# A change to a kernel

A Trainium2 kernel in raw Bass. Each change is traced through the code before it is run; then its result is given, and at the end why.

## The inputs

From the reference program:

~~~python
kernel_name = 'mk_cond_seq_d4_seqx_r8_4a6dd3'
~~~

The reference program's inputs, by name, type and shape:

~~~text
x: float32 [32, 32, 144]
cond_1152: float32 [32, 144]
L0_cond_qkv_w: float32 [144, 432]
L0_cond_qkv_b: float32 [432]
L0_cond_proj_w: float32 [144, 144]
L0_cond_proj_b: float32 [144]
L0_cond_fc1_w: float32 [144, 576]
L0_cond_fc1_b: float32 [576]
L0_cond_fc2_w: float32 [576, 144]
L0_cond_fc2_b: float32 [144]
L0_cond_ada_w: float32 [144, 864]
L0_cond_ada_b: float32 [864]
L1_cond_w_qkv: float32 [144, 432]
L1_cond_b_qkv: float32 [432]
L1_cond_w_proj: float32 [144, 144]
L1_cond_b_proj: float32 [144]
L1_cond_qn_g: float32 [9]
L1_cond_qn_b: float32 [9]
L1_cond_kn_g: float32 [9]
L1_cond_kn_b: float32 [9]
L1_cond_w1: float32 [144, 576]
L1_cond_b1: float32 [576]
L1_cond_w2: float32 [576, 144]
L1_cond_b2: float32 [144]
L1_cond_w_ada: float32 [144, 864]
L1_cond_b_ada: float32 [864]
L2_cond_P: float32 [144, 64]
L2_cond_W: float32 [2016, 144]
L2_cond_b: float32 [2016]
L3_cond_W_qkv: float32 [144, 432]
L3_cond_b_qkv: float32 [432]
L3_cond_W_proj: float32 [144, 144]
L3_cond_b_proj: float32 [144]
L3_cond_W_fc1: float32 [144, 576]
L3_cond_b_fc1: float32 [576]
L3_cond_W_fc2: float32 [576, 144]
L3_cond_b_fc2: float32 [144]
L3_cond_W_ada: float32 [144, 864]
L3_cond_b_ada: float32 [864]
~~~

## The kernel

This version passes the check below. Parts that the changes do not touch are left out, as marked.

~~~python
from contextlib import ExitStack
from math import factorial
import numpy as np
import concourse.bass as bass
from concourse import mybir
F32 = mybir.dt.float32
ALU = mybir.AluOpType
ACT = mybir.ActivationFunctionType
AX = mybir.AxisListType
P = 128
SEQ, TOK, D = 32, 32, 144
T = SEQ * TOK // P
B = P // TOK
C = D // 2
HEADS, DH = 16, 9
HC = HEADS // 2
QKV = 3 * D
VW = DH + 1
G4 = 4
MLP = 4 * D
MC = 5
HT = T // 2
HTOK = HT * P
R = 64
PAIRS = SEQ // 2
SQUARINGS = 5
# ... lines 27 to 34 stand in the diff
    with ExitStack() as ctx:
        def sb(name, shape):
            return ctx.enter_context(nc.sbuf_tensor(name, shape, F32))
        def sem(name):
            return ctx.enter_context(nc.semaphore(name))
        ps = ctx.enter_context(nc.psum_tensor("ps", [P, 8, 512], F32))
# ... lines 41 to 60 left out
        rstd = sb("rstd", [P, T])
        veps = sb("veps", [P, T])
# ... lines 63 to 71 stand in the diff
        kscale = sb("kscale", [C, HC])
# ... lines 73 to 78 stand in the diff
        W = sb("W", [R, R])
        M = sb("M", [R, R])
# ... lines 81 to 84 left out
        dg = sb("dg", [R, 4])
# ... lines 86 to 89 left out
        U = sb("U", [C, 2, 2, R])
        sgn = sb("sgn", [P, R])
        EG = sb("EG", [P, 2, PAIRS, R])
        A, A2 = EG[:, 0], EG[:, 1]
        A3 = sb("A3", [P, PAIRS, R])
        EF = sb("EF", [P, 2, PAIRS, R])
        pol = EF[:, 1]
# ... lines 97 to 111 left out
        o_dram = nc.dram_tensor("o_scratch", (SEQ, HEADS, TOK, DH), F32, kind="Internal").ap()
        v_dram = nc.dram_tensor("v_scratch", (R, SEQ, R), F32, kind="Internal").ap()
# ... lines 114 to 120 stand in the diff
        gseq_ps, gseq_sb, gate_ps, gate_sb = sem("gseq_ps"), sem("gseq_sb"), sem("gate_ps"), sem("gate_sb")
        v_ps, v_sb = sem("v_ps"), sem("v_sb")
        dve = sem("dve")
        act_own = sem("act_own")
        pool_own = sem("pool_own")
        gram_ps, w_ready, bc_ps, m_ready = sem("gram_ps"), sem("w_ready"), sem("bc_ps"), sem("m_ready")
        lit_in, lit_ps, lit_sb, ut_ps, ut_ready, u_ps, u_sb = (
            sem(s) for s in ("lit_in", "lit_ps", "lit_sb", "ut_ps", "ut_ready", "u_ps", "u_sb"))
        diag_ready, isd_ready = sem("diag_ready"), sem("isd_ready")
        a_ready, ex_ps, ex_act, ex_dve = sem("a_ready"), sem("ex_ps"), sem("ex_act"), sem("ex_dve")
        stats_ready, rstd_ready, xn_ready = sem("stats_ready"), sem("rstd_ready"), sem("xn_ready")
        xnT_ps, mod_done = sem("xnT_ps"), sem("mod_done")
        qkv_ps, qkv_sb = sem("qkv_ps"), sem("qkv_sb")
        qk_xc, qk_sq, qk_ss, qk_rstd, qk_norm = (sem(s) for s in ("qk_xc", "qk_sq", "qk_ss", "qk_rstd", "qk_norm"))
        v_spread = sem("v_spread")
        qkT_ps, q_sb, k_sb, k_act, k_dve = sem("qkT_ps"), sem("q_sb"), sem("k_sb"), sem("k_act"), sem("k_dve")
        s_ps, max_done, sub_done, exp_done = sem("s_ps"), sem("max_done"), sem("sub_done"), sem("exp_done")
        pT_ps, pT_sb, o_ps, o_sb = sem("pT_ps"), sem("pT_sb"), sem("o_ps"), sem("o_sb")
        oT_ps, oT_sb, pr_ps, gated1, x_mid = sem("oT_ps"), sem("oT_sb"), sem("pr_ps"), sem("gated1"), sem("x_mid")
        qk_prod, heads_out, o_stored = sem("qk_prod"), sem("heads_out"), sem("o_stored")
        o_back = [sem("o_back0"), sem("o_back1")]
        h_ps, gelu_done, m_ps, gated2, x_end = sem("h_ps"), sem("gelu_done"), sem("m_ps"), sem("gated2"), sem("x_end")
        xT_ps, xT_sb, z_ps, z_sb, y_ps, y_sb, d_ps, x_rot = (
            sem(s) for s in ("xT_ps", "xT_sb", "z_ps", "z_sb", "y_ps", "y_sb", "d_ps", "x_rot"))
# ... lines 145 to 151 stand in the diff
        EX0, EX1 = (3, 4), (5, 6)
        K_ACT = 3
# ... lines 154 to 157 left out
        def _(sp):
            sp.dma_start(cT[:], cond_t).then_inc(ld_cond, 16)
            sp.dma_start(ident[:], eye).then_inc(ld_id, 16)
            sp.dma_start(neg_below[:], below).then_inc(ld_id, 16)
            sp.dma_start(adaw[:, 0], ada_w[0]).then_inc(ld_ada[0], 16)
# ... lines 163 to 179 left out
            for p in range(2):
                sp.dma_start(EG[R * p:R * p + R, 1], v_dram[:, p:SEQ:2, :]).then_inc(ld_v, 16)
            for t in range(T):
                sp.wait_ge(heads_out, t + 1)
                for b in range(B):
                    sp.dma_start(o_dram[B * t + b].rearrange("h t d -> t h d"),
                                 o_heads[TOK * b:TOK * b + TOK, t % 2].rearrange("p (h d) -> p h d", h=HEADS)
                                 ).then_inc(o_stored, 16)
                sp.wait_ge(o_stored, 16 * B * (t + 1))
                if t >= 2:
                    sp.wait_ge(oT_ps, t - 1)
# ... lines 191 to 198 stand in the diff
                sp.dma_start(out.rearrange("(t p) f -> p t f", p=P)[:, HT * h:HT * h + HT],
                             x[:, HT * h:HT * h + HT]).then_inc(stored, 16)
# ... lines 201 to 210 stand in the diff
                mm = pe.matmul(ps[0:R, 7, 0:R], Pm[:, kc, :], Pm[:, kc, :], start=kc == 0, stop=kc == 1)
            mm.then_inc(gram_ps, 1)
            def bcast_row(src, k):
                pe.matmul(ps[0:R, 7, 0:R], ident[0:R, k:k + 1].to_broadcast([R, R]), src[:, :],
# ... lines 215 to 234 left out
            def chain(steps):
                first, chain_at[0] = chain_at[0], min(chain_at[0] + steps, CHAIN)
                for j in range(first, chain_at[0]):
                    chain_step(j)
            def modulation(n):
# ... lines 240 to 242 left out
                w = adaw[:, n % 2]
                for i, kind in enumerate((0, 1, 3, 4)):
# ... lines 245 to 257 stand in the diff
                if i >= 3:
                    pe.wait_ge(gate_sb, i - 2)
# ... lines 260 to 262 left out
            def rotation_generators():
                pe.wait_ge(ld_rot, 16)
                for r in range(2):
                    for kc in range(2):
                        k = C + 1 - kc
                        for q in range(B):
                            col = (r * B + q) * 512
# ... lines 270 to 276 stand in the diff
                            m = (first ^ p) * 8 + i
# ... lines 278 to 286 stand in the diff
                return lambda row, m: buf[row, i, m, :]
            def expm(e):
                if e == 0:
                    pe.wait_ge(gate_sb, NB * T)
# ... lines 291 to 319 stand in the diff
                    pe.wait_ge(mod_done, 2 * i + h - 1)
                if i == 1:
                    pe.wait_ge(ex_act, 2 + SQUARINGS)
                    pe.wait_ge(sub_done, T)
                for t in range(HT * h, HT * h + HT):
                    for c in range(2):
                        mm = pe.transpose(ps[0:C, 2 * h + c, (t % HT) * P:(t % HT + 1) * P],
                                          xn[:, t, c * C:(c + 1) * C], ident[:, :])
                mm.then_inc(xnT_ps, 1)
            def rotate():
                pe.wait_ge(u_sb, 1)
                for h in range(2):
# ... lines 332 to 345 left out
                    for i in range(HT * B // 2):
                        for p in range(2):
                            b = HT * B * h + 2 * i + p
                            row = slice(R * p, R * p + R)
# ... lines 350 to 354 left out
                    for t in range(HT * h, HT * h + HT):
                        if t >= 2:
                            pe.wait_ge(x_rot, t - 1)
                        pe.matmul(ps[:, 6 + t % 2, 0:D], xn_y[0:R, (t % HT) * P:(t % HT + 1) * P], UT[:, :],
                                  start=True, stop=True).then_inc(d_ps, 1)
            for n in range(NB):
                s = n % 2
                if n == 0:
                    chain(CH_START)
                    pe.wait_ge(silu_done, 1)
# ... lines 365 to 374 stand in the diff
                    elif n >= 1:
                        pe.wait_ge(gelu_done, 2 * MC * n)
                        pe.wait_ge(gated2, T * n)
                        if n == 2:
                            pe.wait_ge(x_rot, T)
                    elif t == 1:
                        pe.wait_ge(gseq_sb, 1)
                    chunked(ps[:, 4 + t % 3, 0:QKV], lambda kc, k: xmT[0:k, kc, t * P:(t + 1) * P],
                            lambda kc, k: wq[0:k, s, kc, :]).then_inc(qkv_ps, 1)
# ... lines 384 to 396 left out
                def sum_products(t):
                    pe.wait_ge(qk_prod, t + 1)
                    if t < 2:
                        pe.wait_ge(v_sb, 2)
                    else:
                        pe.wait_ge(sub_done, t - 1)
                    for d in range(DH):
# ... lines 404 to 411 stand in the diff
                    if n == 1:
                        pe.wait_ge(qk_norm, p // 2 + 1)
# ... lines 414 to 442 left out
                def values(t):
# ... lines 444 to 455 left out
                def o_transpose(t):
                    if n == 0:
                        pe.wait_ge(o_back[t % 2], 16 * (t // 2 + 1))
                    else:
                        pe.wait_ge(o_sb, T * na + t + 1)
                    if n or t:
                        pe.wait_ge(gated1, T * n + t)
                    for c in range(2):
                        mm = pe.transpose(ps[0:C, O_BANK[n], c * P:(c + 1) * P], o[:, t % 2, c * C:(c + 1) * C], ident[:, :])
                    mm.then_inc(oT_ps, 1)
                def project(t):
                    pe.wait_ge(oT_sb, T * n + t + 1)
                    if t == 0:
# ... lines 469 to 487 stand in the diff
                        project(st - 4)
# ... lines 489 to 492 left out
                    chain(1)
                    if 0 <= st - 1 < T:
                        probs_transpose(st - 1)
                    if 0 <= st - 2 < T:
                        values(st - 2)
# ... lines 498 to 513 stand in the diff
                        pe.wait_ge(gated2, T * n + t - 1)
                    else:
                        pe.wait_ge(gated1, T * (n + 1))
                    for m in range(MC):
                        rows = P if m < MC - 1 else R + 1
                        mm = pe.matmul(ps[:, FC2_BANK[t % 2], 0:D], hT[0:rows, m, t * P:(t + 1) * P], w2[0:rows, s, m, :],
# ... lines 520 to 527 stand in the diff
                    fc2(t)
        @block.vector
        def _(v):
            own = [0]
            def link(ins):
                own[0] += 1
                ins.then_inc(dve, 1)
                v.wait_ge(dve, own[0])
# ... lines 536 to 541 stand in the diff
                src = ps[0:C, 6, 0:8 * SEQ].rearrange("p (k m) -> p k m", k=4)
                dst = mod[:, n].rearrange("p k c b -> p k (c b)")
                v.tensor_copy(dst[:, 0:4:2], src[:, 0:4:2])
                v.tensor_scalar(dst[:, 1:4:2], src[:, 1:4:2], 1.0, None, ALU.add).then_inc(ada_sb, 1)
# ... lines 546 to 592 left out
            def chain(steps):
                first, chain_at[0] = chain_at[0], min(chain_at[0] + steps, CHAIN)
                for j in range(first, chain_at[0]):
                    chain_step(j)
# ... lines 597 to 602 left out
            def add_eye(buf, c):
                for p in range(2):
                    ins = v.scalar_tensor_tensor(out=buf[R * p:R * p + R], in0=eye_p[p], scalar=c,
                                                 in1=buf[R * p:R * p + R], op0=ALU.mult, op1=ALU.add)
                return ins
            def expm(e):
                if e == 1:
                    v.wait_ge(ex_act, 1)
                    link(v.tensor_scalar(pol, A2, cf[8], None, ALU.mult))
                    link(v.scalar_tensor_tensor(out=pol, in0=A, scalar=cf[7], in1=pol, op0=ALU.mult, op1=ALU.add))
                    add_eye(pol, cf[6]).then_inc(ex_dve, 1)
                elif e == 2:
                    link(v.tensor_scalar(EF[:, 0], A2, cf[5], None, ALU.mult))
                    link(v.scalar_tensor_tensor(out=EF[:, 0], in0=A, scalar=cf[4], in1=EF[:, 0], op0=ALU.mult, op1=ALU.add))
                    link(add_eye(EF[:, 0], cf[3]))
                    v.wait_ge(ex_ps, 3)
                    v.scalar_tensor_tensor(out=halves(pol), in0=pair_banks(EX0), scalar=-1.0, in1=halves(EF[:, 0]),
                                           op0=ALU.mult, op1=ALU.add).then_inc(ex_dve, 1)
                elif e == 3:
                    v.wait_ge(ex_dve, 2)
                    link(v.scalar_tensor_tensor(out=EF[:, 0], in0=A2, scalar=cf[2], in1=A, op0=ALU.mult, op1=ALU.add))
                    link(add_eye(EF[:, 0], 1.0))
                    v.wait_ge(ex_ps, 4)
                    v.scalar_tensor_tensor(out=halves(EF[:, 0]), in0=pair_banks(EX1), scalar=-1.0, in1=halves(EF[:, 0]),
                                           op0=ALU.mult, op1=ALU.add).then_inc(ex_dve, 1)
                elif e == EXPM - 1:
                    v.wait_ge(ex_ps, 5 + 2 * SQUARINGS - 1)
                    link(v.tensor_copy(halves(A3[:]), pair_banks(EX0)))
                    add_eye(A3, -1.0).then_inc(ex_dve, 1)
            def ln_stats(i, h):
# ... lines 633 to 639 stand in the diff
                    v.wait_ge(x_mid, T * (i // 2) + HT * (h + 1))
                for t in range(HT * h, HT * h + HT):
                    ins = v.bn_stats(bn[:, t, :], x[:, t, :])
                link(ins)
                for t in range(HT * h, HT * h + HT):
                    ins = v.bn_aggr(mv[:, t, :], bn[:, t, :])
                ins.then_inc(stats_ready, 1)
            def ln_apply(i, h):
                v.wait_ge(rstd_ready, 2 * i + h + 1)
                if i >= 1:
                    v.wait_ge(xnT_ps, 2 * i + h - 1)
                for t in range(HT * h, HT * h + HT):
                    ins = v.tensor_scalar(xn[:, t, :], x[:, t, :], mv[:, t, 0:1], rstd[:, t:t + 1],
                                          ALU.subtract, ALU.mult)
                ins.then_inc(xn_ready, 1)
            def modulate(i, h):
                n, k = i // 2, 2 * (i % 2)
                if i == 0:
                    v.wait_ge(ada_sb, 1)
                v.wait_ge(xnT_ps, 2 * i + h + 1)
                b0 = HT * B * h
                dst = xmT[0:C, :, HTOK * h:HTOK * (h + 1)].rearrange("p c (b t) -> p c b t", t=TOK)
                scale = mod[:, n, k + 1, :, b0:b0 + HT * B].unsqueeze(3).to_broadcast([C, 2, HT * B, TOK])
                shift = mod[:, n, k, :, b0:b0 + HT * B].unsqueeze(3).to_broadcast([C, 2, HT * B, TOK])
                link(v.tensor_tensor(dst, ps[0:C, 2 * h:2 * h + 2, :].rearrange("p c (b t) -> p c b t", t=TOK),
                                     scale, ALU.mult))
                v.tensor_tensor(dst, dst, shift, ALU.add).then_inc(mod_done, 1)
            for n in range(NB):
                if n == 0:
                    v.wait_ge(gram_ps, 1)
                    v.tensor_copy(W[:], ps[0:R, 7, 0:R]).then_inc(w_ready, 1)
                    v.wait_ge(ld_id, 32)
                    chain(CH_START)
                    modulation(0)
                if n == 2:
# ... lines 675 to 686 stand in the diff
                    v.tensor_scalar(kscale[:], kmask[:], gb[:, 2:3], None, ALU.mult)
                    v.tensor_scalar(kbias[:], kmask[:], gb[:, 3:4], None, ALU.mult)
                    modulation(1)
                    modulation(2)
                    chain(CH_SPREAD)
                    v.wait_ge(ld_v, 32)
                    v.tensor_tensor(A, A2, sgn[:].unsqueeze(1).to_broadcast([P, PAIRS, R]), ALU.mult).then_inc(a_ready, 1)
                    v.wait_ge(a_ready, 1)
                if n == 1:
                    for h in range(2):
# ... lines 697 to 702 left out
                        link(v.tensor_reduce(by_head(qk_sum), qk, AX.X, ALU.add))
                        link(v.tensor_scalar(qk_mean[:], qk_sum[:], 1.0 / DH, None, ALU.mult))
                        v.tensor_tensor(qk, qk, over_head(qk_mean), ALU.subtract).then_inc(qk_xc, 1)
                        v.wait_ge(qk_sq, h + 1)
# ... lines 707 to 712 stand in the diff
                na = n - 1
                def spread_keys(p):
# ... lines 715 to 717 left out
                    for j in range(K_ACT, HC):
                        dst = kexp[0:C, p % 2, :, :, j, :]
                        src = kT[:].rearrange("p (c b t) -> p c b t", c=2, t=TOK)
                        if n == 1:
                            ins = v.tensor_scalar(dst, src, kscale[:, j:j + 1], kbias[:, j:j + 1], ALU.mult, ALU.add)
                        else:
                            ins = v.tensor_scalar(dst, src, kmask[:, j:j + 1], None, ALU.mult)
# ... lines 725 to 728 left out
                def shift_scores(t):
                    v.wait_ge(s_ps, T * n + t + 1)
                    s = by_head(ps[:, t % 2, :])
                    v.tensor_reduce(rowmax[:, t % 2, :], s, AX.X, ALU.max).then_inc(max_done, 1)
                    v.wait_ge(max_done, T * n + t + 1)
                    if na >= 0 and (na or t >= 2):
                        v.wait_ge(pT_ps, T * na + t - 1)
                    v.tensor_tensor(by_head(probs[:, t % 2, :]), s,
                                    rowmax[:, t % 2, :].unsqueeze(2).to_broadcast([P, HEADS, keys]),
                                    ALU.subtract).then_inc(sub_done, 1)
                def normalise(t):
# ... lines 740 to 744 left out
                    v.tensor_tensor(o[:, t % 2, :].rearrange("p (h d) -> p h d", h=HEADS), acc[:, :, 0:DH],
                                    rinv[:, t % 2, :].unsqueeze(2).to_broadcast([P, HEADS, DH]),
                                    ALU.mult).then_inc(o_sb, 1)
                def weigh_heads(t):
                    pr = by_head(probs[:, t % 2, :])
                    values = qkv[:, t, 2 * D:].rearrange("p (k d) -> p d k", k=HEADS)
                    v.wait_ge(exp_done, t + 1)
# ... lines 752 to 767 stand in the diff
                        v.wait_ge(gate_sb, T * NB)
                    if t >= 4:
                        v.wait_ge(x_mid, T * n + t - 3)
                    elif n:
                        v.wait_ge(x_end, T * n)
                    v.tensor_tensor(delta[:, t % 4, :], ps[:, O_BANK[n], 0:D], gates[:, n, t, 0, :],
                                    ALU.mult).then_inc(gated1, 1)
                def gate2(t):
# ... lines 776 to 778 left out
                    else:
# ... lines 780 to 798 stand in the diff
                    if 0 <= st - 4 < T:
                        gate1(st - 4)
                    if st < T:
                        shift_scores(st)
                    chain(1)
                    if st < T and st % 2 == 0 and st // 2 + 1 < T // 2:
                        spread_keys(st // 2 + 1)
# ... lines 806 to 833 stand in the diff
                if n == 2:
# ... lines 835 to 837 left out
            def pair_banks(banks):
# ... lines 839 to 841 left out
            def expm(e):
                if e == 0:
                    a.wait_ge(ex_ps, 1)
                    a.mul(halves(A2), pair_banks(EX0), -1.0).then_inc(ex_act, 1)
                elif e == 1:
                    a.wait_ge(ex_ps, 2)
                    a.copy(halves(A3[:]), pair_banks(EX1)).then_inc(ex_act, 1)
                elif e == 4:
                    a.wait_ge(ex_ps, 5)
                    a.copy(halves(EF[:, 1]), pair_banks(EX0)).then_inc(ex_act, 1)
                elif 5 <= e < EXPM - 1:
                    i = e - 5
                    dst = EG if i % 2 == 0 else EF
                    a.wait_ge(ex_ps, 5 + 2 * i + 1)
                    a.copy(halves(dst[:, 0]), pair_banks(EX0))
                    a.wait_ge(ex_ps, 5 + 2 * i + 2)
                    a.copy(halves(dst[:, 1]), pair_banks(EX1)).then_inc(ex_act, 1)
            for n in range(NB):
                if n == 2:
                    for h in range(2):
# ... lines 862 to 868 left out
                        ydst = xn_y[0:R].rearrange("p (i q t) -> p i q t", q=2, t=TOK)
# ... lines 870 to 875 stand in the diff
                        a.wait_ge(v_spread, 2)
                    a.copy(qkv[:, t, :], ps[:, 4 + t % 3, 0:QKV]).then_inc(qkv_sb, 1)
                    if n == 1 and t % HT == HT - 1:
# ... lines 879 to 888 stand in the diff
                        a.wait_ge(v_ps, r + 1)
# ... lines 890 to 897 left out
                def spread(p, part):
                    if part == 0:
                        a.wait_ge(qkT_ps, 4 * na + p + 1)
                        dst = qT[:, :, 2 * p * P:2 * (p + 1) * P]
                        src = ps[0:C, 4, :].rearrange("p (c t) -> p c t", c=2)
# ... lines 903 to 913 left out
                    for j in (range(0, 1) if part == 0 else range(1, K_ACT)):
                        dst = kexp[0:C, p % 2, :, :, j, :]
                        src = kT[:].rearrange("p (c b t) -> p c b t", c=2, t=TOK)
                        if n == 1:
                            ins = a.activation(dst, src, ACT.Identity, bias=kbias[:, j:j + 1], scale=kscale[:, j:j + 1])
                        else:
                            ins = a.activation(dst, src, ACT.Copy, scale=kmask[:, j:j + 1])
# ... lines 921 to 931 left out
                def o_out(t):
                    a.wait_ge(oT_ps, T * n + t + 1)
                    if n or t >= 2:
                        a.wait_ge(pr_ps, T * n + t - 1)
                    a.copy(oT[0:C, t % 2], ps[0:C, O_BANK[n], 0:2 * P].rearrange("p (c t) -> p c t", c=2)).then_inc(oT_sb, 1)
# ... lines 937 to 949 stand in the diff
                    if 0 <= st - 1 < T:
# ... lines 951 to 955 left out
                for i in range(2 * MC):
                    h, m = divmod(i, MC)
                    a.wait_ge(h_ps, 2 * MC * n + i + 1)
# ... lines 959 to 964 left out
        def _(g):
            own = [0]
            def link(ins):
# ... lines 968 to 973 stand in the diff
                g.wait_ge(gated, T * n + t + 1)
                g.tensor_tensor(x[:, t, :], x[:, t, :], delta[:, t % 4, :], ALU.add).then_inc(done, 1)
            def ln_rstd(i, h):
                t = slice(HT * h, HT * h + HT)
                g.wait_ge(stats_ready, 2 * i + h + 1)
# ... lines 979 to 990 stand in the diff
                            g.wait_ge(s_ps, t - 1)
                        q_, k_ = (qkv[:, t, i * D:(i + 1) * D].rearrange("p (h d) -> p d h", h=HEADS) for i in range(2))
                        g.tensor_tensor(prod_slot[t % 2].rearrange("p (d h k) -> p d h k", d=DH, h=HEADS),
                                        q_.unsqueeze(3).to_broadcast([P, DH, HEADS, HEADS]),
                                        k_.unsqueeze(2).to_broadcast([P, DH, HEADS, HEADS]),
                                        ALU.mult).then_inc(qk_prod, 1)
                        if t >= 6:
                            add_delta(n, t - 6, gated1, x_mid)
                    g.wait_ge(st_v, 16 * 2 * B)
                    g.wait_ge(gate_ps, T * NB)
                    link(g.memset(vexp[:], 0.0))
# ... lines 1002 to 1017 stand in the diff
                    for b in range(B):
                        for q in range(G4):
                            src = qkv[TOK * b:TOK * b + TOK, HT * h:HT * h + HT, 2 * D:].rearrange(
                                "p t (g s d) -> p t g s d", g=4, s=G4)[:, :, :, q, :]
                            dst = vexp[TOK * q:TOK * q + TOK].rearrange(
# ... lines 1023 to 1034 stand in the diff
    o[0:C, 0], o[0:C, 1], o[C, 0] = w[0:C], w[C:D], b
    return o
# ... lines 1037 to 1061 left out
    scale = 2.0 ** -SQUARINGS
# ... lines 1063 to 1083 left out
~~~

## The check

Each version is built for the chip and then run in the instruction-level simulator with its race detector on. The run must end, and the outputs must be finite and agree with the reference within bounds. A version can fail by a data race, a semaphore race, a deadlock, NaN or inf, wrong values, a read of memory that it has not written, or a refusal by the build. The simulator fills memory that was never written with NaN and refuses most reads of bytes that still belong to an earlier tile.

## Change 1, to the kernel above

~~~diff
--- before.py
+++ after.py
@@ -27,8 +27,8 @@
 EPS, QK_EPS = 1e-6, 1e-5
 NB = 3
 CHAIN = 2 * R + 3
-CH_START, CH_QKV, CH_SPREAD, CH_SUM, CH_EXPM = 3, 2, 12, 3, 2
-ISD_TILE = 4
+CH_START, CH_QKV, CH_SPREAD, CH_SUM, CH_EXPM = 3, 2, 12, 4, 4
+ISD_TILE = (R - CH_START - CH_QKV * 4 - CH_SPREAD) // (CH_SUM + CH_EXPM) + 1
 EXPM = 5 + SQUARINGS
 def fused_blocks(nc, x_in, cond_t, ada_w, qkv_w, proj_w, fc1_w, fc2_w, qk_gb, rot_w, p_in, pt_in,
                  eye, head_mask, below, seq_mask, skew, out):
@@ -63,9 +63,9 @@
         qk_sum = sb("qk_sum", [P, 4 * 2 * HEADS])
         qk_mean = sb("qk_mean", [P, 4 * 2 * HEADS])
         qk_rs = sb("qk_rs", [P, 4 * 2 * HEADS])
-        wq = sb("wq", [C + 1, 2, 2, QKV])
-        wp = sb("wp", [C + 1, 2, 2, D])
-        w1 = sb("w1", [C + 1, 2, 2, MLP])
+        wq = sb("wq", [P, 2, 2, QKV])
+        wp = sb("wp", [P, 2, 2, D])
+        w1 = sb("w1", [P, 2, 2, MLP])
         w2 = sb("w2", [P, 2, MC, D])
         ident = sb("ident", [P, P])
         kmask = sb("kmask", [C, HC])
@@ -73,6 +73,7 @@
         kbias = sb("kbias", [C, HC])
         gb = sb("gb", [C, 4])
         half_neg = sb("half_neg", [P, 1])
+        qk_eps = sb("qk_eps", [P, 1])
         cT = sb("cT", [C, 2, SEQ])
         sT = sb("sT", [P, 2, SEQ])
         neg_below = sb("neg_below", [R, R])
@@ -114,7 +115,7 @@
         ld_const, ld_cond, ld_x, ld_p = sem("ld_const"), sem("ld_cond"), sem("ld_x"), sem("ld_p")
         ld_ada = [sem(f"ld_ada{n}") for n in range(NB)]
         ld_rot, ld_v, st_v = sem("ld_rot"), sem("ld_v"), sem("st_v")
-        ld_id = sem("ld_id")
+        ld_id, pads_set = sem("ld_id"), sem("pads_set")
         ld_wq = [sem(f"ld_wq{n}") for n in range(NB)]
         ld_w = [sem(f"ld_w{n}") for n in range(NB)]
         silu_done, ones_set, ada_ps, ada_sb = sem("silu_done"), sem("ones_set"), sem("ada_ps"), sem("ada_sb")
@@ -145,7 +146,6 @@
         stored = sem("stored")
         LNS = 2 * NB
         ATT = T + 4
-        ATT0 = T + 5
         FC2_BANK = (6, 3)
         SPREAD_BANK = (2, 3, 4)
         O_BANK = (2, 3, 3)
@@ -191,8 +191,8 @@
                 sp.dma_start(o[:, t % 2, :], o_dram.rearrange("n h t d -> (n h t d)").rearrange(
                     "(i p f) -> i p f", p=P, f=D)[t]).then_inc(o_back[t % 2], 16)
             sp.wait_ge(m_ps, T)
-            sp.dma_start(wq[:, 0], qkv_w[2]).then_inc(ld_wq[2], 16)
-            for w, src in ((wp, proj_w), (w1, fc1_w), (w2, fc2_w)):
+            sp.dma_start(wq[0:C + 1, 0], qkv_w[2]).then_inc(ld_wq[2], 16)
+            for w, src in ((wp[0:C + 1], proj_w), (w1[0:C + 1], fc1_w), (w2, fc2_w)):
                 sp.dma_start(w[:, 0], src[2]).then_inc(ld_w[2], 16)
             for h in range(2):
                 sp.wait_ge(x_end, T * (NB - 1) + HT * (h + 1))
@@ -201,10 +201,10 @@
             sp.wait_ge(stored, 32)
         @block.tensor
         def _(pe):
-            def chunked(dst, lhs, rhs, bias=True):
-                k = C + 1 if bias else C
-                pe.matmul(dst, lhs(0, k), rhs(0, k), start=True, stop=False)
-                return pe.matmul(dst, lhs(1, C), rhs(1, C), start=False, stop=True)
+            def chunked(dst, lhs, rhs, padded=True):
+                k0, k1 = (P, P) if padded else (C + 1, C)
+                pe.matmul(dst, lhs(0, k0), rhs(0, k0), start=True, stop=False)
+                return pe.matmul(dst, lhs(1, k1), rhs(1, k1), start=False, stop=True)
             pe.wait_ge(ld_id, 32)
             pe.wait_ge(ld_p, 32)
             for kc in range(2):
@@ -245,13 +245,14 @@
                     for c in range(2):
                         col = kind * D + c * C
                         mm = chunked(ps[0:C, 6, (2 * i + c) * SEQ:(2 * i + c + 1) * SEQ],
-                                     lambda kc, k: w[0:k, kc, col:col + C], lambda kc, k: sT[0:k, kc, :])
+                                     lambda kc, k: w[0:k, kc, col:col + C], lambda kc, k: sT[0:k, kc, :],
+                                     padded=False)
                 mm.then_inc(ada_ps, 1)
                 if n >= 1:
                     pe.wait_ge(gseq_sb, n)
                 for i, kind in enumerate((2, 5)):
                     mm = chunked(ps[0:SEQ, 5, i * D:(i + 1) * D], lambda kc, k: sT[0:k, kc, :],
-                                 lambda kc, k: w[0:k, kc, kind * D:(kind + 1) * D])
+                                 lambda kc, k: w[0:k, kc, kind * D:(kind + 1) * D], padded=False)
                 mm.then_inc(gseq_ps, 1)
             def spread_gates(i):
                 pe.wait_ge(gseq_sb, i // T + 1)
@@ -270,7 +271,7 @@
                             mm = pe.matmul(ps[32 * q:32 * q + 32, r, :], sT[0:k, kc, :], rotw[0:k, kc, col:col + 512],
                                            start=kc == 0, stop=kc == 1)
                     mm.then_inc(v_ps, 1)
-            def pair_products(banks, lhs, rhs):
+            def pair_products(banks, lhs, rhs, every):
                 for first in range(2):
                     for i in range(8):
                         for p in range(2):
@@ -278,9 +279,10 @@
                             row = slice(R * p, R * p + R)
                             mm = pe.matmul(ps[row, banks[m // 8], (m % 8) * R:(m % 8 + 1) * R],
                                            lhs(row, m), rhs(row, m), start=True, stop=True)
-                    if first == 0:
-                        chain(1)
+                        if (first * 8 + i + 1) % every == 0 and (first, i) != (1, 7):
+                            chain(1)
                 mm.then_inc(ex_ps, 1)
+                chain(1)
             def mat(buf):
                 return lambda row, m: buf[row, m, :]
             def half_of(buf, i):
@@ -291,29 +293,28 @@
                     pe.wait_ge(gseq_sb, NB)
                     pe.wait_ge(ada_sb, NB)
                     pe.wait_ge(a_ready, 1)
-                    pair_products(EX0, mat(A), mat(A))
+                    pair_products(EX0, mat(A), mat(A), 4)
                 elif e == 1:
                     pe.wait_ge(ex_act, 1)
-                    pair_products(EX1, mat(A2), mat(A))
+                    pair_products(EX1, mat(A2), mat(A), 4)
                 elif e == 2:
                     pe.wait_ge(ex_act, 2)
                     pe.wait_ge(ex_dve, 1)
-                    pair_products(EX0, mat(A3), mat(pol))
+                    pair_products(EX0, mat(A3), mat(pol), 4)
                 elif e == 3:
                     pe.wait_ge(ex_dve, 2)
-                    pair_products(EX1, mat(A3), mat(pol))
+                    pair_products(EX1, mat(A3), mat(pol), 4)
                 elif e == 4:
                     pe.wait_ge(ex_dve, 3)
-                    pair_products(EX0, half_of(EF, 0), lambda row, m: ident[row, row])
+                    pair_products(EX0, half_of(EF, 0), lambda row, m: ident[row, row], 4)
                 else:
                     i = e - 5
                     src = EF if i % 2 == 0 else EG
                     pe.wait_ge(ex_act, 3 + i)
-                    pair_products(EX0, half_of(src, 1), half_of(src, 0))
+                    every = 8 if i < SQUARINGS - 1 else 4
+                    pair_products(EX0, half_of(src, 1), half_of(src, 0), every)
                     if i < SQUARINGS - 1:
-                        pair_products(EX1, half_of(src, 0), half_of(src, 1))
-                if e < 5 or e == EXPM - 1:
-                    chain(CH_EXPM - 1)
+                        pair_products(EX1, half_of(src, 0), half_of(src, 1), every)
             def ln_transpose(i, h):
                 pe.wait_ge(xn_ready, 2 * i + h + 1)
                 if i >= 1:
@@ -365,10 +366,11 @@
                     modulation(0)
                 if n == 2:
                     rotate()
-                for h in range(2):
-                    ln_transpose(2 * n, h)
+                ln_transpose(2 * n, 0)
                 pe.wait_ge(ld_wq[n], 16)
                 for t in range(T):
+                    if t == 2:
+                        ln_transpose(2 * n, 1)
                     pe.wait_ge(mod_done, 4 * n + t // HT + 1)
                     if t >= 3:
                         pe.wait_ge(qkv_sb, T * n + t - 2)
@@ -404,8 +406,8 @@
                         mm = pe.matmul(ps[:, t % 2, 0:HEADS * HEADS], ident[:, :],
                                        prod_slot[t % 2][:, d * HEADS * HEADS:(d + 1) * HEADS * HEADS],
                                        start=d == 0, stop=d == DH - 1)
-                        if d % 3 == 1:
-                            chain(CH_SUM // 3)
+                        if d % 2 == 1:
+                            chain(CH_SUM // 4)
                     mm.then_inc(s_ps, 1)
                 def qk_transpose(p):
                     pe.wait_ge(qkv_sb, T * n + (T if p == 0 else 2 * p + 2))
@@ -469,19 +471,22 @@
                         pe.wait_ge(ld_w[n], 16 * 3)
                     chunked(ps[:, O_BANK[n], 0:D], lambda kc, k: oT[0:k, t % 2, kc, :],
                             lambda kc, k: wp[0:k, s, kc, :]).then_inc(pr_ps, 1)
-                if n == 0:
-                    for st in range(ATT0):
-                        if 0 <= st - 5 < T:
-                            project(st - 5)
-                        if st < T:
-                            sum_products(st)
-                        else:
-                            chain(CH_SUM)
-                        if st < EXPM:
-                            expm(st)
-                        if 0 <= st - 4 < T:
-                            o_transpose(st - 4)
-                else:
+                for st in range(0 if n else ATT):
+                    if 0 <= st - 4 < T:
+                        project(st - 4)
+                    if st < T:
+                        sum_products(st)
+                    elif st < EXPM:
+                        chain(CH_SUM)
+                    if st < EXPM:
+                        expm(st)
+                    else:
+                        chain(2)
+                    if 0 <= st - 3 < T:
+                        o_transpose(st - 3)
+                    if st == ATT - 2:
+                        ln_transpose(2 * n + 1, 0)
+                if n:
                     qk_transpose(0)
                 for st in range(ATT if n else 0):
                     if 0 <= st - 4 < T:
@@ -498,16 +503,21 @@
                     if 0 <= st - 3 < T:
                         o_transpose(st - 3)
                     chain(1)
+                    if st == ATT - 2:
+                        ln_transpose(2 * n + 1, 0)
                 def fc1(h):
                     pe.wait_ge(mod_done, 4 * n + 2 + h + 1)
                     for m in range(MC):
                         i = MC * h + m
+                        if i == 3:
+                            ln_transpose(2 * n + 1, 1)
                         if i >= 2:
                             pe.wait_ge(gelu_done, 2 * MC * n + i - 1)
                         rows = min(P, MLP - P * m)
                         chunked(ps[0:rows, 4 + i % 2, :], lambda kc, k: w1[0:k, s, kc, m * P:m * P + rows],
                                 lambda kc, k: xmT[0:k, kc, HTOK * h:HTOK * (h + 1)]).then_inc(h_ps, 1)
-                        chain(1)
+                        if i < 2 or i >= MC:
+                            chain(1)
                 def fc2(t):
                     pe.wait_ge(gelu_done, 2 * MC * n + MC * (t // HT + 1))
                     if t >= 2:
@@ -520,8 +530,6 @@
                                        start=m == 0, stop=m == MC - 1)
                     mm.then_inc(m_ps, 1)
                     chain(1)
-                ln_transpose(2 * n + 1, 0)
-                ln_transpose(2 * n + 1, 1)
                 fc1(0)
                 fc1(1)
                 for t in range(T):
@@ -536,6 +544,7 @@
             link(v.memset(sT[64:P, :, :], 1.0))
             v.memset(xmT[64:P, :, :], 1.0)
             v.memset(oT[64:P, :, :, :], 1.0)
+            v.memset(qk_eps[:], QK_EPS)
             v.memset(half_neg[:], -0.5).then_inc(ones_set, 1)
             def modulation(n):
                 v.wait_ge(ada_ps, n + 1)
@@ -633,7 +642,7 @@
                 if i == 0:
                     v.wait_ge(ld_x, 16)
                 elif i == 4:
-                    v.wait_ge(x_rot, HT * (h + 1))
+                    v.wait_ge(x_rot, T)
                 elif i % 2 == 0:
                     v.wait_ge(x_end, x_updates(i // 2) - HT * (1 - h))
                 else:
@@ -675,12 +684,15 @@
                     for t in range(T):
                         v.wait_ge(d_ps, t + 1)
                         v.tensor_tensor(x[:, t, :], x[:, t, :], ps[:, 6 + t % 2, 0:D], ALU.add).then_inc(x_rot, 1)
-                for h in range(2):
-                    ln_stats(2 * n, h)
-                for h in range(2):
-                    ln_apply(2 * n, h)
-                for h in range(2):
-                    modulate(2 * n, h)
+                if n != 1:
+                    ln_stats(2 * n, 0)
+                    ln_apply(2 * n, 0)
+                    ln_stats(2 * n, 1)
+                    modulate(2 * n, 0)
+                else:
+                    ln_stats(2 * n, 1)
+                ln_apply(2 * n, 1)
+                modulate(2 * n, 1)
                 if n == 0:
                     chain(CH_QKV * HT)
                     v.wait_ge(ld_const, 16 * 4)
@@ -707,6 +719,7 @@
                         v.tensor_reduce(by_head(qk_sum), xn[:].rearrange("p a (g d) -> p (a g) d", d=DH).rearrange(
                             "p (t g) d -> p t g d", t=HT), AX.X, ALU.add).then_inc(qk_ss, 1)
                         v.wait_ge(qk_rstd, h + 1)
+                        link(v.reciprocal(qk_rs[:], qk_mean[:]))
                         v.tensor_tensor(qk, qk, over_head(qk_rs), ALU.mult).then_inc(qk_norm, 1)
                         if h == 0:
                             chain(HT)
@@ -752,16 +765,20 @@
                     link(v.tensor_reduce(rowmax[:, t % 2, :], pr, AX.X, ALU.add))
                     link(v.reciprocal(rinv[:, t % 2, :], rowmax[:, t % 2, :]))
                     prod = prod_pv.rearrange("p (h d k) -> p h d k", h=HEADS, d=DH)
-                    link(v.tensor_tensor(prod, pr.unsqueeze(2).to_broadcast([P, HEADS, DH, HEADS]),
-                                         values.unsqueeze(1).to_broadcast([P, HEADS, DH, HEADS]), ALU.mult))
-                    chain(1)
                     if t >= 2:
                         v.wait_ge(o_stored, 16 * B * (t - 1))
                     dst = o_heads[:, t % 2].rearrange("p (h d) -> p h d", h=HEADS)
-                    link(v.tensor_reduce(dst, prod, AX.X, ALU.add))
+                    for g in range(4):
+                        hs = slice(4 * g, 4 * g + 4)
+                        if g == 2 and t + 1 < T:
+                            shift_scores(t + 1)
+                        link(v.tensor_tensor(prod[:, hs], pr[:, hs].unsqueeze(2).to_broadcast([P, 4, DH, HEADS]),
+                                             values.unsqueeze(1).to_broadcast([P, 4, DH, HEADS]), ALU.mult))
+                        chain(1)
+                        link(v.tensor_reduce(dst[:, hs], prod[:, hs], AX.X, ALU.add))
+                        chain(1)
                     v.tensor_tensor(dst, dst, rinv[:, t % 2, :].unsqueeze(2).to_broadcast([P, HEADS, DH]),
                                     ALU.mult).then_inc(heads_out, 1)
-                    chain(1)
                 def gate1(t):
                     v.wait_ge(pr_ps, T * n + t + 1)
                     if n == 0 and t == 0:
@@ -780,19 +797,29 @@
                         v.wait_ge(x_mid, T * (n + 1))
                     v.tensor_tensor(delta[:, t % 4, :], ps[:, FC2_BANK[t % 2], 0:D], gates[:, n, t, 1, :],
                                     ALU.mult).then_inc(gated2, 1)
-                for st in range(0 if n else ATT0):
-                    if 0 <= st - 5 < T:
-                        gate1(st - 5)
-                    if 0 <= st - 1 < T:
+                def mlp_norm(st):
+                    if st == T:
+                        ln_stats(2 * n + 1, 0)
+                    if st == T + 1:
+                        ln_apply(2 * n + 1, 0)
+                    if st == ATT - 1:
+                        modulate(2 * n + 1, 0)
+                for st in range(0 if n else ATT):
+                    if 0 <= st - 4 < T:
+                        gate1(st - 4)
+                    if st == 0:
+                        chain(CH_SUM)
+                        shift_scores(0)
+                        chain(CH_EXPM)
+                    elif st <= T:
                         weigh_heads(st - 1)
-                        chain(CH_SUM - 2)
+                    elif st < EXPM:
+                        chain(CH_SUM + CH_EXPM)
                     else:
-                        chain(CH_SUM)
-                    if st < T:
-                        shift_scores(st)
+                        chain(2)
                     if st < EXPM:
-                        chain(CH_EXPM)
                         expm(st)
+                    mlp_norm(st)
                 if n:
                     spread_keys(0)
                 for st in range(ATT if n else 0):
@@ -806,28 +833,34 @@
                     if 0 <= st - 2 < T:
                         normalise(st - 2)
                     chain(1)
-                for h in range(2):
-                    ln_stats(2 * n + 1, h)
-                for h in range(2):
-                    ln_apply(2 * n + 1, h)
-                for h in range(2):
-                    modulate(2 * n + 1, h)
-                chain(2 * MC)
+                    mlp_norm(st)
+                ln_stats(2 * n + 1, 1)
+                chain(2)
+                ln_apply(2 * n + 1, 1)
+                modulate(2 * n + 1, 1)
+                chain(MC)
                 for t in range(T):
                     gate2(t)
                     chain(1)
+                    if n == 0 and t == HT:
+                        ln_stats(2, 0)
+                    if n == 0 and t == HT + 2:
+                        ln_apply(2, 0)
+                if n == 0:
+                    modulate(2, 0)
         @block.scalar
         def _(a):
             a.dma_start(Pm[:], p_in).then_inc(ld_p, 16)
             a.dma_start(PT[:], pt_in).then_inc(ld_p, 16)
-            a.dma_start(wq[:, 0], qkv_w[0]).then_inc(ld_wq[0], 16)
             a.wait_ge(ld_cond, 16)
             a.wait_ge(dve, 1)
             a.activation(sT[0:C], cT[:], ACT.Silu).then_inc(silu_done, 1)
-            for w, src in ((wp, proj_w), (w1, fc1_w), (w2, fc2_w)):
+            a.wait_ge(pads_set, 1)
+            a.dma_start(wq[0:C + 1, 0], qkv_w[0]).then_inc(ld_wq[0], 16)
+            for w, src in ((wp[0:C + 1], proj_w), (w1[0:C + 1], fc1_w), (w2, fc2_w)):
                 a.dma_start(w[:, 0], src[0]).then_inc(ld_w[0], 16)
-            a.dma_start(wq[:, 1], qkv_w[1]).then_inc(ld_wq[1], 16)
-            for w, src in ((wp, proj_w), (w1, fc1_w), (w2, fc2_w)):
+            a.dma_start(wq[0:C + 1, 1], qkv_w[1]).then_inc(ld_wq[1], 16)
+            for w, src in ((wp[0:C + 1], proj_w), (w1[0:C + 1], fc1_w), (w2, fc2_w)):
                 a.dma_start(w[:, 1], src[1]).then_inc(ld_w[1], 16)
             def gates_by_sequence(n):
                 a.wait_ge(gseq_ps, n + 1)
@@ -870,6 +903,9 @@
                         for p in range(2):
                             ins = a.copy(ydst[:, :, p, :], ps[0:R, 4 + p, 0:HTOK // 2].rearrange("p (i t) -> p i t", t=TOK))
                         ins.then_inc(y_sb, 1)
+                def deviation(h):
+                    a.wait_ge(qk_ss, h + 1)
+                    a.activation(qk_mean[:], qk_sum[:], ACT.Sqrt, bias=qk_eps[:, 0:1], scale=1.0 / DH).then_inc(qk_rstd, 1)
                 for t in range(T):
                     a.wait_ge(qkv_ps, T * n + t + 1)
                     if n == 2:
@@ -879,10 +915,12 @@
                         h = t // HT
                         a.wait_ge(qk_xc, h + 1)
                         a.wait_ge(xnT_ps, 4 * n + 2)
-                        if h == 1:
-                            a.wait_ge(qk_ss, 1)
                         a.activation(xn[:].rearrange("p a b -> p (a b)").rearrange("p (t g) -> p t g", t=HT),
                                      qkv[:, HT * h:HT * h + HT, 0:2 * D], ACT.Square).then_inc(qk_sq, 1)
+                    if n == 1 and t == HT + 1:
+                        deviation(0)
+                if n == 1:
+                    deviation(1)
                 if n == 0:
                     gates_by_sequence(1)
                     for r in range(2):
@@ -937,13 +975,13 @@
                 if n:
                     spread(0, 0)
                     spread(0, 1)
-                for st in range(0 if n else ATT0):
+                for st in range(0 if n else ATT):
                     if st < T:
                         exponential(st)
                     if st < EXPM:
                         expm(st)
-                    if 0 <= st - 4 < T:
-                        o_out(st - 4)
+                    if 0 <= st - 3 < T:
+                        o_out(st - 3)
                 for st in range(ATT if n else 0):
                     if st // 2 + 1 < T // 2:
                         spread(st // 2 + 1, st % 2)
@@ -968,6 +1006,10 @@
                 own[0] += 1
                 ins.then_inc(pool_own, 1)
                 g.wait_ge(pool_own, own[0])
+            for w in (wq, wp, w1):
+                ins = g.memset(w[64:P], 0.0)
+            link(ins)
+            g.sem_inc(pads_set, 1)
             g.wait_ge(ones_set, 1)
             link(g.tensor_scalar(dg[:, 2:3], half_neg[0:R, 0:1], -1.0, None, ALU.mult))
             def add_delta(n, t, gated, done):
@@ -979,12 +1021,16 @@
                 link(g.tensor_scalar(veps[:, t], mv[:, t, 1], EPS, None, ALU.add))
                 g.tensor_tensor(rstd[:, t], veps[:, t], half_neg[:].to_broadcast([P, HT]), ALU.pow).then_inc(rstd_ready, 1)
             for n in range(NB):
-                for h in range(2):
-                    ln_rstd(2 * n, h)
+                if n != 1:
+                    ln_rstd(2 * n, 0)
+                ln_rstd(2 * n, 1)
                 if n == 0:
                     g.wait_ge(v_ps, 2)
                     for t in range(T):
                         g.wait_ge(qkv_sb, t + 1)
+                        if t == ISD_TILE:
+                            g.wait_ge(diag_ready, 1)
+                            g.tensor_tensor(dg[:, 1:2], dg[:, 0:1], dg[:, 2:3], ALU.pow).then_inc(isd_ready, 1)
                         if t == 1:
                             g.wait_ge(gseq_ps, NB)
                         if t >= 2:
@@ -1002,16 +1048,7 @@
                     for q in range(B):
                         link(g.memset(vexp[32 * q:32 * q + 32].rearrange("p s g (h d) -> p (s g) h d", h=G4)[:, :, q, DH:VW], 1.0))
                     link(g.memset(hT[R:P, MC - 1, :], 1.0))
-                    for t in range(2, T):
-                        if t == ISD_TILE:
-                            g.wait_ge(diag_ready, 1)
-                            g.tensor_tensor(dg[:, 1:2], dg[:, 0:1], dg[:, 2:3], ALU.pow).then_inc(isd_ready, 1)
-                        add_delta(n, t, gated1, x_mid)
                 for h in range(2 if n else 0):
-                    if n == 1:
-                        g.wait_ge(qk_ss, h + 1)
-                        link(g.tensor_scalar(qk_mean[:], qk_sum[:], 1.0 / DH, QK_EPS, ALU.mult, ALU.add))
-                        g.tensor_tensor(qk_rs[:], qk_mean[:], half_neg[:].to_broadcast([P, 4 * 2 * HEADS]), ALU.pow).then_inc(qk_rstd, 1)
                     g.wait_ge(qkv_sb, T * n + HT * (h + 1))
                     if n == 2:
                         g.wait_ge(o_ps, T)
@@ -1023,12 +1060,15 @@
                                 "p (t b) g (s d) -> p t b g s d", b=B, s=G4)[:, HT * h:HT * h + HT, b, :, q, 0:DH]
                             link(g.tensor_copy(dst, src))
                     g.sem_inc(v_spread, 1)
-                for t in range(T if n else 0):
+                for t in range(0 if n else 2, T):
                     add_delta(n, t, gated1, x_mid)
-                for h in range(2):
-                    ln_rstd(2 * n + 1, h)
+                    if t == HT:
+                        ln_rstd(2 * n + 1, 0)
+                ln_rstd(2 * n + 1, 1)
                 for t in range(T):
                     add_delta(n, t, gated2, x_end)
+                    if n == 0 and t == HT:
+                        ln_rstd(2, 0)
 def with_bias_row(w, b):
     n = w.shape[1]
     o = np.zeros((C + 1, 2, n), np.float32)
~~~

### Trace

1. Hunks in order.
- Constants: CH_SUM and CH_EXPM become 4, ISD_TILE becomes a formula.
- `wq`, `wp`, `w1` grow to 128 partitions; `qk_eps` and semaphore `pads_set` are new; `ATT0` goes.
- SP and ACT weight loads address `[0:C + 1]`; ACT waits `pads_set` first.
- `chunked` contracts over 128 rows unless `padded=False`.
- PE: `pair_products` chains by `every`; `ln_transpose(2n,1)` moves to QKV tile 2; `sum_products` chains on odd d; the n=0 stage loop shrinks to ATT; `ln_transpose(2n+1,0)` moves to stage ATT-2, half 1 to fc1 i=3.
- DVE: split LayerNorm, four-group `weigh_heads` with `shift_scores(t + 1)` inside, `mlp_norm`, early LN half of block 1, `reciprocal` for the qk norm.
- ACT: `deviation` by Sqrt; n=0 loop to ATT.
- Pool: pad memsets, isd moved into the product loop, qk pow removed, `ln_rstd` moved.

2. Padding. Do rows 73..127 hold something valid? `g.memset(w[64:P], 0.0)` covers both slots and both kc. Only the last memset is linked; the GPSIMD page of the Trainium skill says each core runs its own share of instructions in turn, and all three use the same partitions, so completion of the last covers the others. `g.sem_inc(pads_set, 1)` follows, and ACT waits before `wq[0:C + 1, 0]`, so rows 64..72 are overwritten in order. PE reads after `ld_wq` or `ld_w`. `xmT[64:P]` and `oT[64:P]` are 1.0 in both chunks, and 1.0 times 0 is 0. Row 72 of chunk 1 is zero, since `o = np.zeros((C + 1, 2, n)` and only `o[C, 0]` gets b. Modulation keeps 73/72 rows by `padded=False`. Values hold. A free dimension is unchanged, so per-partition space grows only by `qk_eps`.

3. Chain counts, T=8, HT=4, EXPM=10, ATT=12. `sum_products`: d=1,3,5,7 gives 4. One `pair_products` with every=4 chains after 4, 8, 12, then once at the end: 4. With every=8: 1+1, twice: 4. The last squaring uses every=4 once: 4. So PE takes 8 per stage 0..9, then 2 in stages 10, 11. DVE: stage 0 has 4+4; stages 1..8 have 2 per group over 4 groups; stage 9 has 8; then 2. Equal. In fc1 of any block PE has i=0,1 and 5..9: 7; DVE has `chain(2)` and `chain(MC)`: 7. At fc2 each has one per tile.

4. Can the interleaving deadlock? DVE stage s>=1 runs `gate1(s-4)`, two groups (4 chain steps), `shift_scores(s)`, two more groups, `expm(s)`. PE runs `project(s-4)`, 4 steps before `s_ps`, 4 around `expm`. The PE's expm waits (`ex_dve` 1, 2, 3 at e=2, 3, 4) come from the previous DVE stage; `ex_act` 3+i comes from the previous ACT stage. `weigh_heads(s-1)` waits `exp_done` s, produced by ACT in its stage s-1. No cycle.
`shift_scores(t+1)` writes slot (t+1)%2 of `probs` and `rowmax`; the surrounding groups read slot t%2. Bank (t+1)%2 is rewritten by `sum_products(t+3)`, which waits `sub_done` t+2. `prod[:, hs]` shapes are [P,4,9,16], reduced to [P,4,9].

5. ISD: (64-3-8-12)//8+1 = 6. Stage 5 covers chain steps 63..70. Pool reaches tile 6 after product 5, which needs `s_ps` 4 from stage 3. Does waiting on `diag_ready` starve stage 5? `sum_products(5)` needs `qk_prod` 6, already issued. Product 6 is wanted in stage 6. The chain step raising `diag_ready` is left out; the formula puts step 64 in stage 5, which fits.

6. Output path at n=0. `o_transpose(t)` at stage t+3 waits `o_back` (heads finished in DVE stage t+1) and `gated1` t (`gate1(t-1)`, first in DVE stage t+3, fed by `project(t-1)`, first in PE stage t+3). ACT `o_out(t)` is in stage t+3, `project(t)` in t+4. Closes. `gate1(4)` waits `x_mid` 1: Pool `add_delta(0,0)` at product tile 6. Closes.

7. Early MLP norm. Stage 8: `ln_stats(1,0)` waits `x_mid` 4, `gated1` 4 being past. Pool reaches `ln_rstd(1,0)` after add_delta 4, whose `gate1(4)` opens DVE stage 8. Stage 9: `ln_apply(1,0)` waits `rstd_ready` 3. PE at the end of stage 10 waits `xn_ready` 3, `sub_done` 8, `ex_act` 7 (e=0,1,4 and 5..8: seven). Banks 0, 1 were last read by `shift_scores(6)` and `shift_scores(7)`, earlier on DVE. Stage 11: `modulate(1,0)` waits `xnT_ps` 3. Half 1: PE writes banks 2, 3 at i=3 after `xn_ready` 4, which follows `gate1(7)` (bank 2) and the e=9 copy (bank 3). fc1 banks 4, 5 are covered by `mod_done` 3 and `ex_act` 7. For n>=1 `xn_ready` likewise follows `gate1(7)` on bank 3.

8. Block crossing. `ln_stats(2,0)` after `gate2(4)` needs `x_end`; `x_updates` is left out, 4 is the fitting value. Pool's `ln_rstd(2,0)` follows add_delta 4 and needs `stats_ready` 5; `gate2(7)` needs only `x_end` 4. `modulate(2,0)` waits `xnT_ps` 5 from the PE at the start of n=1. Semaphore order on all engines stays (1,1), (2,0), (2,1). At n=2 all three of DVE, PE and Pool take both halves.

9. First QKV split. DVE `modulate(0,1)` waits `xnT_ps` 2, which the PE now gives at t=2, while DVE's `chain(CH_QKV * HT)` comes after it. Would a PE chain at t=0 or 1 deadlock? The PE's chain lines in the QKV loop are left out. For n=1, DVE runs `chain(HT)` after half 0 of qk norm, which needs QKV tiles 0..3, so chaining sits naturally at t>=4; then there is no cycle. This is not settled by a printed line.

10. qk norm. `deviation(0)` at t=5 waits `qk_ss` 1; DVE then waits `qk_rstd` 1 and takes the reciprocal. It needs `qkv_ps` 6, which the PE increments before the hidden part of its t=5 trip; the step chained at t=4 must not need the DVE step held behind `qk_rstd`. The removed `a.wait_ge(qk_ss, 1)` before Square h=1 is replaced by the one inside `deviation(0)`, earlier on ACT. `qk_eps` is written by DVE before `ones_set` and read after `qk_ss`. `qk_mean` is overwritten after the subtract. sqrt(sum/9+eps) and reciprocal give the former power.

11. Weighing: counts, banks and pads agree throughout. The riskiest access is the padded read of `wq` rows 73..127, closed by `a.wait_ge(pads_set, 1)`. The residual risk is a deadlock between the moved transposes or `deviation(0)` and the unseen QKV chain lines. The forecast is a pass.

Verdict before the run: it passes the check (chance of passing: 80 in 100).

### Result

The version passed the check.

## Why change 1 passed

A near version deadlocked:

~~~text
DeadlockException: Deadlock detected!
simulate(): machine quiescent with 30 timeline(s) still parked — deadlock:
  core 0 I-1373: parked on SemWait { wait: SyncWait { sync_type: semaphore, id: 134, ant_name: Some("m_ready"), wait_mode: sem_ge_imm, wait_value: Some(58), wait_reg: None }, receive_overhead_ns: 29 }
  core 0 I-147: parked on SemWait { wait: SyncWait { sync_type: semaphore, id: 188, ant_name: Some("x_end"), wait_mode: sem_ge_imm, wait_value: Some(20), wait_reg: None }, receive_overhead_ns: 0 }
[cut]
~~~

From that version to this one:

~~~diff
--- before.py
+++ after.py
@@ -916,8 +916,8 @@
                         a.wait_ge(qk_xc, h + 1)
                         a.wait_ge(xnT_ps, 4 * n + 2)
-                        if h == 1:
-                            deviation(0)
                         a.activation(xn[:].rearrange("p a b -> p (a b)").rearrange("p (t g) -> p t g", t=HT),
                                      qkv[:, HT * h:HT * h + HT, 0:2 * D], ACT.Square).then_inc(qk_sq, 1)
+                    if n == 1 and t == HT + 1:
+                        deviation(0)
                 if n == 1:
                     deviation(1)
~~~

The easiest place to break is the exchange between ACT and DVE for the n = 1 qk norm. For half 0, DVE raises `qk_xc` to 1, waits `qk_sq` 1, raises `qk_ss` to 1, then holds at `v.wait_ge(qk_rstd, h + 1)`. Only `deviation(0)` on ACT raises `qk_rstd` to 1. DVE raises `qk_xc` to 2 only in its half 1 trip, after that wait.

The near version called `deviation(0)` at t = 7, behind `a.wait_ge(qk_xc, h + 1)` with h = 1. By the code that wait for `qk_xc` 2 could be met only after `qk_rstd` 1, and `qk_rstd` 1 came only behind it: an order that no schedule can complete.

The message shows only two of the 30 parked waits. `m_ready` at 58 is likely the PE stopped in a chain step that the held DVE never made. `x_end` at 20 matches SP's store of the first half, 16 + 4. The pair itself is not printed.

This version calls `deviation(0)` under `if n == 1 and t == HT + 1:`, at t = 5. In the printed lines, its wait for `qk_ss` 1 needs from ACT nothing after the Square issued at t = 3. DVE is therefore released before ACT reaches the `qk_xc` 2 wait at t = 7.

On a chip. No chip run of this version is shown, and a pass in the simulator leaves that open.

The trace in hindsight. The forecast was right. Step 10 decided it in part: it put `deviation(0)` at t = 5 behind `qk_ss` 1, with `qk_rstd` 1 releasing DVE. It did not follow on to the `qk_xc` 2 wait at t = 7, and step 11 named `deviation(0)` only as a residual deadlock risk against the unseen QKV chain lines, not against this wait.

One number in step 10 is false: "It needs `qkv_ps` 6". With n = 1 the wait `T * n + t + 1` is 8 + 5 + 1 = 14.

Steps 5, 9 and 10 met left-out chain lines, and step 8 guessed at the hidden `x_updates` and the waits of `gate2`. The pass shows that none of these deadlocked or raced in the simulated run, and it settles step 9's open doubt there.

To carry over. When a reply to another engine is moved among semaphore waits, check that no wait placed before it on its own queue can be met only after the other engine has received that reply.
